# A change to a kernel

A Trainium2 kernel in raw Bass. Each change is traced through the code before it is run; then its result is given, and at the end why.

## The inputs

The reference program's inputs, by name, type and shape:

~~~text
x: float32 [96, 512]
src: int32 [1536]
dst: int32 [1536]
edge_type_2: int32 [1536]
edge_type_8: int32 [1536]
edge_weight: float32 [1536]
L0_gnn_Wq: float32 [512, 512]
L0_gnn_Wk: float32 [512, 512]
L0_gnn_Wv: float32 [512, 512]
L0_gnn_bq: float32 [512]
L0_gnn_bk: float32 [512]
L0_gnn_bv: float32 [512]
L1_gnn_basis1: float32 [30, 512, 512]
L1_gnn_att1: float32 [2, 30]
L1_gnn_gate_w1: float32 [2, 512, 1]
L1_gnn_root1: float32 [512, 512]
L1_gnn_bias1: float32 [512]
L1_gnn_basis2: float32 [30, 512, 512]
L1_gnn_att2: float32 [2, 30]
L1_gnn_gate_w2: float32 [2, 512, 1]
L1_gnn_root2: float32 [512, 512]
L1_gnn_bias2: float32 [512]
L2_gnn_W1: float32 [512, 1024]
L2_gnn_a_src1: float32 [4, 256]
L2_gnn_a_dst1: float32 [4, 256]
L2_gnn_b1: float32 [1024]
L2_gnn_W2: float32 [1024, 1024]
L2_gnn_a_src2: float32 [4, 256]
L2_gnn_a_dst2: float32 [4, 256]
L2_gnn_b2: float32 [1024]
L2_gnn_Wfc: float32 [1024, 512]
L2_gnn_bfc: float32 [512]
L3_gnn_basis0: float32 [4, 512, 512]
L3_gnn_comp0: float32 [8, 4]
L3_gnn_bias0: float32 [512]
L3_gnn_loop0: float32 [512, 512]
L3_gnn_basis1: float32 [4, 512, 512]
L3_gnn_comp1: float32 [8, 4]
L3_gnn_bias1: float32 [512]
L3_gnn_loop1: float32 [512, 512]
~~~

## The kernel

This version passes the check below. Parts that the changes do not touch are left out, as marked.

~~~python
from contextlib import ExitStack
import concourse.bass as bass
from concourse import mybir
F32 = mybir.dt.float32
BF16 = mybir.dt.bfloat16
I32 = mybir.dt.int32
ALU = mybir.AluOpType
ACT = mybir.ActivationFunctionType
X = mybir.AxisListType.X
N = 96
D = 512
E = 1536
P = 128
EC = E // P
KC = D // P
HEADS, HD = 8, 64
NB, NR = 30, 2
BLOCKS = 4
BP = NB * BLOCKS
GROUPS, STEPS = 4, 4
TILE = BLOCKS * GROUPS * STEPS
TILES = D // TILE
HALVES = 2
SLOTS = 8
LOOP_TILES = SLOTS // HALVES
GH, GC = 4, 256
GD = GH * GC
ET, EB = 8, 4
EPS = 1e-5
ABSENT = -1e30
ROW_BV, ROW_L1B, ROW_B1, ROW_B2, ROW_BFC, ROW_L3B, ROW_A = 0, 1, 3, 5, 7, 8, 10
ROWS = 18
def gnn_blocks(nc, io, out):
    with ExitStack() as ctx:
        def sb(name, shape, dt=F32):
            return ctx.enter_context(nc.sbuf_tensor(name, shape, dt))
        def sem(name):
            return ctx.enter_context(nc.semaphore(name))
# ... lines 39 to 42 left out
        avec = early[0:N, :].rearrange("p (g f) -> p g f", g=4)
        late = sb("late", [P, KC * 5 * N + 128])
        root2 = late[:, 0:4 * D].rearrange("p (k f) -> p k f", k=KC)
        zT = late[:, 0:KC * 5 * N].rearrange("p (k f) -> p k f", k=KC)
        wqk = sb("wqk", [P, 2, KC, HD])
        mixed = sb("mixed", [N, NR, TILES * P])
        gat_h = mixed[:, 0, :]
        gat_o = mixed[:, 1, :]
# ... lines 51 to 55 left out
        hT = sb("hT", [P, 8, N])
        v = yT[0:N].rearrange("p t n -> p (t n)")[:, 0:D]
        qk = y_now[0:HD, 0:2, :]
        ident = sb("ident", [P, P])
        iota = sb("iota", [P, N])
        ones = sb("ones", [N, N])
        uniform = sb("uniform", [N, N])
        rows = sb("rows", [ROWS, D])
# ... lines 64 to 82 left out
        gat_count = sb("gat_count", [N, N])
        absent = sb("absent", [N, N])
        is_type = sb("is_type", [P, EC, ET])
        typed = sb("typed", [P, EC, EB, ET])
        coef = sb("coef", [P, EC, 2, EB])
        work = sb("work", [P, 2, 2 * EB * N])
        score = work[0:N, 0, 0:GH * N].rearrange("p (g s) -> p g s", g=GH)
        score2 = work[0:N, 0, GH * N:2 * GH * N].rearrange("p (g s) -> p g s", g=GH)
        alphaT = work[0:N, 1, 0:GH * N].rearrange("p (g s) -> p g s", g=GH)
        dot_out = [work[0:N, a, c:c + GC] for a, c in ((0, 0), (0, GH * N), (1, GH * N))]
        expand = work[0:2 * NR, 1, GH * N + GC:GH * N + GC + BP].rearrange("p (b k) -> p b k", b=NB)
        al = sb("al", [N, 2, GH])
        stat = sb("stat", [N, 32])
        z_exp = sb("z_exp", [N, NR])
        gate = sb("gate", [N, NR])
        bank = [ctx.enter_context(nc.psum_tensor(f"bank{i}", [P, D], F32)) for i in range(8)]
        W1 = ring[:, 0, :].rearrange("p (k f) -> p k f", k=4)
        W2 = ring[:, 1:3, :].rearrange("p s (k f) -> p (s k) f", k=4)
        Wfc = ring[:, 3, :].rearrange("p (k f) -> p k f", k=8)
        conv_w = [[ring[:, slot, c * 4 * D:(c + 1) * 4 * D].rearrange("p (k f) -> p k f", k=KC) for slot, c in at]
                  for at in (((4, 0), (4, 1), (5, 0), (5, 1), (6, 0)), ((7, 0), (7, 1), (0, 0), (0, 1), (6, 1)))]
        names = """x_in edges_in rel_in wqk_in wv_in bias_in bqk_in rows_in gate_in att_in etype_in weight_in comp_in
            root1_in root2_in w1_in w1b_in w2_in w2b_in wfc_in b0a_in b0b_in loops_in b1a_in b1b_in out_done
            ident_ready iota_ready consts_ready edges_float hots_ready hot0_ready
            half_free w_copied y_ready contracted
            counts_done rel_ready edge_mask gat_mask
            ln_stats ln_var ln_rstd ln_scaled h_ready hT_done hT_ready hT_high_done hT_high_ready
            qk_done qk_ready v_done v_ready scores_done masked max_ready exp_ready att_norm att_turned att_turned_ready
            attn_done x_ready
            expand_ready attp_done attp_ready block_ready attw_zero attw_ready gateT_done gateT_ready
            gates_done z_ready gate_p1 gate_ready mixed_zero mixed_ready yT_done yT_a yT_ready agg_started
            coef_steps coef_ready hot_c_ready hot_w_ready hot_w_used mix_ready
            avec_done avec_ready
            proj_a proj_b h_copied al_ready diag_ready e_done softmax_step s_masked s_exp alpha_ready alpha_done alphaT_ready
            gat_out_a gat_out_b gat_ready_a gat_ready_b
            fc_done zT_done zT_dve zT_act conv_done result_ready""".split()
        s = {n: sem(n) for n in names}
        half_in = [sem(f"half_in{i}") for i in range(SLOTS)]
        block = ctx.enter_context(nc.Block())
        def row(ap):
            return ap.rearrange("(a f) -> a f", a=1)
        def chunked(w):
            return w.rearrange("(k p) f -> p k f", p=P)
        BN, MEAN, VAR, VAR_EPS, RSTD, NEG_MAX, EXP_SUM, EXP_RCP, NEG_HALF = 0, 6, 7, 10, 11, 8, 9, 12, 16
        GAT_MAX, GAT_SUM, GAT_RCP = 20, 24, 28
        def pick(r, of=ROWS):
            return ident[0:of, r:r + 1].broadcast_to([of, N])
        def rstd_pow(pool, n):
            pool.wait_ge(s["consts_ready"], 1)
            pool.wait_ge(s["ln_var"], n)
            nc.gpsimd.tensor_tensor(stat[:, RSTD:RSTD + 1], stat[:, VAR_EPS:VAR_EPS + 1],
                                    stat[:, NEG_HALF:NEG_HALF + 1], ALU.pow).then_inc(s["ln_rstd"], 1)
        def copy_hT_high(act, n):
            act.wait_ge(s["hT_high_done"], n)
            nc.scalar.copy(hT[:, 4:8, :], bank[4][:, 0:4 * N].rearrange("p (k n) -> p k n", k=4)
                           ).then_inc(s["hT_high_ready"], 1)
        def edge_coefficients(dve):
            dve.wait_ge(s["etype_in"], 16)
            dve.wait_ge(s["comp_in"], 32)
            dve.wait_ge(s["weight_in"], 16)
            nc.vector.tensor_copy(edge_f[:, 3, :], edge_i[:, 3, :]).then_inc(s["coef_steps"], 1)
            dve.wait_ge(s["coef_steps"], 1)
            nc.vector.tensor_tensor(is_type[:], edge_f[:, 3, :].unsqueeze(2).broadcast_to([P, EC, ET]),
                                    iota[:, 0:ET].unsqueeze(1).broadcast_to([P, EC, ET]), ALU.is_equal
                                    ).then_inc(s["coef_steps"], 1)
            dve.wait_ge(s["coef_steps"], 2)
            for layer in range(2):
                nc.vector.tensor_tensor(
                    typed[:], is_type[:].unsqueeze(2).broadcast_to([P, EC, EB, ET]),
                    comp[:, layer, :].rearrange("p (t b) -> p b t", t=ET).unsqueeze(1).broadcast_to([P, EC, EB, ET]),
                    ALU.mult).then_inc(s["coef_steps"], 1)
                dve.wait_ge(s["coef_steps"], 3 + 2 * layer)
                nc.vector.tensor_reduce(coef[:, :, layer, :], typed[:], X, ALU.add).then_inc(s["coef_steps"], 1)
                dve.wait_ge(s["coef_steps"], 4 + 2 * layer)
            both = coef[:].rearrange("p e l b -> p e (l b)")
            nc.vector.tensor_tensor(both, both, weight[:].unsqueeze(2).broadcast_to([P, EC, 2 * EB]), ALU.mult
                                    ).then_inc(s["coef_ready"], 1)
        def gat_softmax(dve, g):
            def step(ins, n):
                ins.then_inc(s["softmax_step"], 1)
                dve.wait_ge(s["softmax_step"], 7 * g + n)
            def per_head(ap):
                return ap.unsqueeze(2).broadcast_to([N, GH, N])
            def every_head(ap):
                return ap.unsqueeze(1).broadcast_to([N, GH, N])
            dve.wait_ge(s["e_done"], g + 1)
            step(nc.vector.tensor_tensor(score, bank[5][0:N, 0:GH * N].rearrange("p (g n) -> p g n", g=GH),
                                         per_head(al[:, 1, :]), ALU.add), 1)
            step(nc.vector.scalar_tensor_tensor(out=score2, in0=score, scalar=0.2, in1=score,
                                                op0=ALU.mult, op1=ALU.max), 2)
            step(nc.vector.tensor_tensor(score, score2, every_head(absent[:]), ALU.add), 3)
            step(nc.vector.tensor_reduce(stat[:, GAT_MAX:GAT_MAX + GH], score, X, ALU.max), 4)
            nc.vector.tensor_tensor(score, score, per_head(stat[:, GAT_MAX:GAT_MAX + GH]), ALU.subtract
                                    ).then_inc(s["s_masked"], 1)
            dve.wait_ge(s["s_exp"], g + 1)
            step(nc.vector.tensor_tensor(score2, score2, every_head(gat_count[:]), ALU.mult), 5)
            step(nc.vector.tensor_reduce(stat[:, GAT_SUM:GAT_SUM + GH], score2, X, ALU.add), 6)
            step(nc.vector.reciprocal(stat[:, GAT_RCP:GAT_RCP + GH], stat[:, GAT_SUM:GAT_SUM + GH]), 7)
            nc.vector.tensor_tensor(score2, score2, per_head(stat[:, GAT_RCP:GAT_RCP + GH]), ALU.mult
                                    ).then_inc(s["alpha_ready"], 1)
        def basis_tile(pe, layer, it, u):
            for half in range(HALVES):
                slot = HALVES * u + half
                pe.wait_ge(half_in[slot], it * 16 + (layer * TILES // LOOP_TILES + 1) * 16)
                for step in range(STEPS // HALVES):
                    q = half * (STEPS // HALVES) + step
                    for j in range(GROUPS):
                        c = (j * (STEPS // HALVES) + step) * D
                        mm = nc.tensor.matmul(bank[u % 2][32 * j:32 * j + 32, :],
                                              att_w[:, layer, q * 32:(q + 1) * 32], ring[0:BP, slot, c:c + D],
                                              start=(q == 0), stop=(q == STEPS - 1))
                mm.then_inc(s["half_free"], 1)
            mm_tile = it * LOOP_TILES + (layer * TILES + u + 1)
            pe.wait_ge(s["w_copied"], mm_tile)
            pe.wait_ge(s["y_ready"], mm_tile)
            nc.tensor.matmul(bank[2][0:N, :], y_now[:, u, :], w_sb[:, u % 2, :], start=False, stop=True,
                             skip_group_check=True).then_inc(s["contracted"], 1)
        def open_edge_mixes(pe):
            pe.wait_ge(s["yT_ready"], 2)
            for n in range(2):
                nc.tensor.matmul(bank[6 + n][0:N, 0:EB * N], ident[0:1, 1:N + 1],
                                 ones[0:1, :].unsqueeze(1).broadcast_to([1, EB, N]), start=True, stop=True,
                                 skip_group_check=True)
        def edge_mix(pe, c, b):
            pe.wait_ge(s["hot_c_ready"], c + 1)
            pe.wait_ge(s["hot_w_ready"], c + 1)
            for n in range(2):
                mm = nc.tensor.matmul(bank[6 + n][0:N, 0:EB * N], src_c[:, b, :],
                                      work[:, b, n * EB * N:(n + 1) * EB * N], start=False, stop=True,
                                      skip_group_check=True)
            mm.then_inc(s["hot_w_used"], 1)
        def gat_vectors(pe):
            pe.wait_ge(s["rows_in"], 16 * 9)
            for g in range(8):
                if g >= 2:
                    pe.wait_ge(s["avec_ready"], g - 1)
                nc.tensor.matmul(bank[4 + g % 2][0:N, :], pick(ROW_A + g), rows[:], start=True, stop=True
                                 ).then_inc(s["avec_done"], 1)
            pe.wait_ge(s["avec_ready"], 8)
        def gat_transposes(pe, g):
            def turn(source, first, to, done):
                for k in range(4):
                    c = (first + k) * P
                    mm = nc.tensor.transpose(to[:, k * N:(k + 1) * N], source[:, c:c + P], ident[0:N, 0:N])
                mm.then_inc(s[done], 1)
            if g == 0:
                pe.wait_ge(s["h_ready"], 4)
                turn(h, 0, bank[3], "hT_done")
            else:
                pe.wait_ge(s["gat_ready_a"], g)
                turn(gat_o, 0, bank[3], "hT_done")
                pe.wait_ge(s["gat_ready_b"], g)
                turn(gat_o, 4, bank[4], "hT_high_done")
            pe.wait_ge(s["hT_ready"], 4 + g)
        def late_loads(sp):
            sp.dma_start(edge_i[:, 3, :], io["edge_type_8"].rearrange("(p c) -> p c", p=P)).then_inc(s["etype_in"], 16)
            sp.dma_start(weight[:], io["edge_weight"].rearrange("(p c) -> p c", p=P)).then_inc(s["weight_in"], 16)
            for layer in range(2):
                sp.dma_start(comp[:, layer, :], io[f"L3_gnn_comp{layer}"].rearrange("t b -> (t b)").partition_broadcast(P)
                              ).then_inc(s["comp_in"], 16)
            single = ((ROW_BFC, "L2_gnn_bfc"), (ROW_L3B, "L3_gnn_bias0"), (ROW_L3B + 1, "L3_gnn_bias1"))
            double = ((ROW_B1, io["L2_gnn_b1"]), (ROW_B2, io["L2_gnn_b2"]))
            avecs = [io[f"L2_gnn_{n}"].rearrange("g c -> (g c)") for n in ("a_src1", "a_dst1", "a_src2", "a_dst2")]
            for r, name in single:
                sp.dma_start(rows[r:r + 1, :], row(io[name])).then_inc(s["rows_in"], 16)
            for r, ap in double + tuple((ROW_A + 2 * n, a) for n, a in enumerate(avecs)):
                sp.dma_start(rows[r:r + 2, :], ap.rearrange("(a f) -> a f", a=2)).then_inc(s["rows_in"], 16)
            sp.dma_start(root2, chunked(io["L1_gnn_root2"])).then_inc(s["root2_in"], 16)
        @block.sync
        def _(sp):
# ... lines 253 to 272 left out
            def slot_free(slot):
                sp.wait_ge(s["half_free"], 2 * TILES * HALVES + slot + 1)
# ... lines 275 to 284 left out
            def bases(to, basis, b):
                return sp.dma_start(to, basis[b:b + 2].rearrange("b (k p) f -> p (b k) f", p=P))
# ... lines 287 to 292 left out
            sp.dma_start(conv_w[1][4], chunked(io["L3_gnn_loop1"])).then_inc(s["loops_in"], 16)
            slot_free(7)
            bases(ring[:, 7, :].rearrange("p (c f) -> p c f", c=8), io["L3_gnn_basis1"], 0).then_inc(s["b1a_in"], 16)
            sp.wait_ge(s["proj_b"], 1)
            bases(ring[:, 0, :].rearrange("p (c f) -> p c f", c=8), io["L3_gnn_basis1"], 2).then_inc(s["b1b_in"], 16)
            sp.wait_ge(s["result_ready"], 1)
            sp.dma_start(out, x[:]).then_inc(s["out_done"], 16)
            sp.wait_ge(s["out_done"], 16)
        @block.gpsimd
        def _(pool):
            nc.gpsimd.memset(stat[0:1, 13:14], 0.0).then_inc(s["half_free"], SLOTS)
            nc.gpsimd.memset(stat[0:1, 14:15], 0.0).then_inc(s["contracted"], LOOP_TILES)
            nc.gpsimd.memset(stat[0:1, 15:16], 0.0).then_inc(s["hot_w_used"], 2)
            nc.gpsimd.iota(iota[:], [[1, N]], base=0, channel_multiplier=0,
# ... lines 307 to 332 left out
        def _(act):
# ... lines 334 to 348 left out
            for layer in range(2):
                act.wait_ge(s["gates_done"], layer + 1)
                nc.scalar.activation(z_exp[:], bank[4][0:N, 0:NR], ACT.Exp, scale=-1.0).then_inc(s["z_ready"], 1)
                act.wait_ge(s["yT_done"], 2 * layer + 1)
                if layer:
                    act.wait_ge(s["y_ready"], TILES)
                nc.scalar.copy(yT[:, 0:4, :], bank[5][:, 0:4 * N].rearrange("p (t n) -> p t n", t=4)
                               ).then_inc(s["yT_a"], 1)
                with act.Fori(0, TILES // LOOP_TILES) as it:
                    for u in range(LOOP_TILES):
                        act.wait_ge(s["half_free"], it * SLOTS + (SLOTS + HALVES * (layer * TILES + u + 1)))
                        nc.scalar.copy(w_sb[:, u % 2, :], bank[u % 2][:]).then_inc(s["w_copied"], 1)
                if layer == 0:
                    for g in range(8):
                        act.wait_ge(s["avec_done"], g + 1)
                        nc.scalar.copy(avec[:, g // 2, (g % 2) * D:(g % 2 + 1) * D], bank[4 + g % 2][0:N, :]
                                       ).then_inc(s["avec_ready"], 1)
            for g in range(2):
                if g == 1:
                    copy_hT_high(act, 1)
                act.wait_ge(s["proj_a"], g + 1)
                nc.scalar.copy(gat_h[:, 0:D], bank[0][0:N, :]).then_inc(s["h_copied"], 1)
                act.wait_ge(s["proj_b"], g + 1)
                nc.scalar.copy(gat_h[:, D:GD], bank[1][0:N, :]).then_inc(s["h_copied"], 1)
                act.wait_ge(s["s_masked"], g + 1)
                nc.scalar.activation(score2, score, ACT.Exp).then_inc(s["s_exp"], 1)
                act.wait_ge(s["gat_out_b"], g + 1)
                nc.scalar.activation(gat_o[:, D:GD], bank[2][0:N, :], ACT.Relu).then_inc(s["gat_ready_b"], 1)
            copy_hT_high(act, 2)
            for layer in range(2):
                for k in (1, 3):
                    act.wait_ge(s["zT_done"], layer * KC + k + 1)
                    nc.scalar.copy(zT[:, k, :], bank[3 + k][:, 0:5 * N]).then_inc(s["zT_act"], 1)
        @block.vector
        def _(dve):
            def layer_norm(n):
                nc.vector.bn_stats(stat[:, BN:BN + 6], x[:]).then_inc(s["ln_stats"], 1)
                dve.wait_ge(s["ln_stats"], 2 * n - 1)
                nc.vector.bn_aggr(stat[:, MEAN:MEAN + 2], stat[:, BN:BN + 6]).then_inc(s["ln_stats"], 1)
                dve.wait_ge(s["ln_stats"], 2 * n)
                nc.vector.tensor_scalar(stat[:, VAR_EPS:VAR_EPS + 1], stat[:, VAR:VAR + 1], EPS, None, ALU.add
                                        ).then_inc(s["ln_var"], 1)
                dve.wait_ge(s["ln_rstd"], n)
                nc.vector.tensor_scalar(h[:], x[:], stat[:, MEAN:MEAN + 1], stat[:, RSTD:RSTD + 1], ALU.subtract, ALU.mult
                                        ).then_inc(s["ln_scaled"], 1)
                dve.wait_ge(s["ln_scaled"], n)
                nc.vector.tensor_scalar(h[:], h[:], 0.0, None, ALU.max).then_inc(s["h_ready"], 1)
            def copy_hT(n):
                dve.wait_ge(s["hT_done"], n)
                nc.vector.tensor_copy(hT[:, 0:4, :], bank[3][:, 0:4 * N].rearrange("p (k n) -> p k n", k=4)
                                      ).then_inc(s["hT_ready"], 1)
            dve.wait_ge(s["x_in"], 16)
            layer_norm(1)
# ... lines 402 to 467 left out
            for layer in range(2):
# ... lines 469 to 493 left out
                if layer == 0:
                    nc.vector.tensor_scalar(h[:], bank[2][0:N, :], 0.0, None, ALU.max).then_inc(s["h_ready"], 1)
                else:
                    nc.vector.tensor_tensor(x[:], x[:], bank[2][0:N, :], ALU.add).then_inc(s["x_ready"], 1)
                    dve.wait_ge(s["x_ready"], 2)
                    layer_norm(3)
            for g in range(2):
                copy_hT(4 + g)
                if g == 0:
                    for n in range(2):
                        dve.wait_ge(s["hot_w_used"], 2 + EC)
                        nc.vector.tensor_copy(mix3[:, n, 0:EB * N], bank[6 + n][0:N, 0:EB * N]).then_inc(s["mix_ready"], 1)
                        nc.vector.tensor_copy(mix3[:, n, EB * N:], ident[0:N, 0:N]).then_inc(s["mix_ready"], 1)
                for half in range(2):
                    dve.wait_ge(s["h_copied"], 2 * g + half + 1)
                    dve.wait_ge(s["avec_ready"], 8)
                    for head in (2 * half, 2 * half + 1):
                        for n in range(2):
                            cols = slice(head * GC, (head + 1) * GC)
                            dot = 2 * head + n
                            if dot >= len(dot_out):
                                dve.wait_ge(s["al_ready"], 8 * g + dot - len(dot_out) + 1)
                            nc.vector.tensor_tensor_reduce(
                                out=dot_out[dot % len(dot_out)], in0=gat_h[:, cols], in1=avec[:, 2 * g + n, cols], scale=1.0, scalar=0.0,
                                op0=ALU.mult, op1=ALU.add, accum_out=al[:, n, head:head + 1]).then_inc(s["al_ready"], 1)
                dve.wait_ge(s["al_ready"], 8 * (g + 1))
                nc.vector.tensor_tensor(score, ident[0:N, 0:N].unsqueeze(1).broadcast_to([N, GH, N]),
                                        al[:, 0, :].unsqueeze(2).broadcast_to([N, GH, N]), ALU.mult
                                        ).then_inc(s["diag_ready"], 1)
                gat_softmax(dve, g)
                dve.wait_ge(s["alpha_done"], g + 1)
                nc.vector.tensor_copy(alphaT, bank[6][0:N, 0:GH * N].rearrange("p (g n) -> p g n", g=GH)
                                      ).then_inc(s["alphaT_ready"], 1)
                dve.wait_ge(s["gat_out_a"], g + 1)
                nc.vector.tensor_scalar(gat_o[:, 0:D], bank[7][0:N, :], 0.0, None, ALU.max).then_inc(s["gat_ready_a"], 1)
            copy_hT(6)
            dve.wait_ge(s["fc_done"], 1)
            nc.vector.tensor_tensor(x[:], x[:], bank[0][0:N, :], ALU.add).then_inc(s["x_ready"], 1)
            dve.wait_ge(s["x_ready"], 3)
            layer_norm(4)
# ... lines 534 to 539 left out
                    nc.vector.tensor_scalar(h[:], bank[7][0:N, :], 0.0, None, ALU.max).then_inc(s["h_ready"], 1)
# ... lines 541 to 543 left out
        def _(pe):
            def transposes(source, n, to, done):
                for k in range(4):
                    c = (n + k) * P
                    mm = nc.tensor.transpose(to[:, k * N:(k + 1) * N], source[:, c:c + P], ident[0:N, 0:N])
                mm.then_inc(s[done], 1)
# ... lines 550 to 592 left out
            for layer in range(2):
# ... lines 594 to 614 left out
                for t in range(TILES):
# ... lines 616 to 619 left out
                    if t % 4 == 3:
                        mm.then_inc(s["yT_done"], 1)
                pe.wait_ge(s["attw_ready"], 4)
                if layer:
                    open_edge_mixes(pe)
                rounds = TILES // LOOP_TILES
                with pe.Fori(0, rounds) as it:
                    for u in range(LOOP_TILES):
                        basis_tile(pe, layer, it, u)
                        if layer:
                            for n in range(EC // rounds * u // LOOP_TILES, EC // rounds * (u + 1) // LOOP_TILES):
                                edge_mix(pe, it * (EC // rounds) + n, n % 2)
            for g in range(2):
                chunks = 4 * (g + 1)
                gat_transposes(pe, g)
                W = (W1, W2)[g]
                for half in range(2):
                    if half == 0:
                        pe.wait_ge(s[("w1_in", "w2_in")[g]], 16)
                    for k in range(chunks):
                        if k == 4 and half == 0:
                            pe.wait_ge(s["hT_high_ready"], 1)
                            pe.wait_ge(s["w2b_in"], 16)
                        if k == 0 and half == 1 and g == 0:
                            pe.wait_ge(s["w1b_in"], 16)
                        mm = nc.tensor.matmul(bank[half][0:N, :], hT[:, k, :], W[:, k, half * D:(half + 1) * D],
                                              start=(k == 0), stop=(k == chunks - 1))
                    mm.then_inc(s[("proj_a", "proj_b")[half]], 1)
                if g == 0:
                    pe.wait_ge(s["mix_ready"], 4)
                for half, ps in enumerate((bank[7], bank[2])):
                    nc.tensor.matmul(ps[0:N, :], pick((ROW_B1, ROW_B2)[g] + half), rows[:], start=True, stop=False)
                pe.wait_ge(s["diag_ready"], g + 1)
                nc.tensor.matmul(bank[5][0:N, 0:GH * N], ones[:], score.rearrange("p g n -> p (g n)"),
                                 start=True, stop=True).then_inc(s["e_done"], 1)
                pe.wait_ge(s["alpha_ready"], g + 1)
                for head in range(GH):
                    mm = nc.tensor.transpose(bank[6][0:N, head * N:(head + 1) * N], score2[:, head, :], ident[0:N, 0:N])
                mm.then_inc(s["alpha_done"], 1)
                pe.wait_ge(s["alphaT_ready"], g + 1)
                for head in range(GH):
                    ps = (bank[7], bank[2])[head // 2]
                    c = head % 2 * GC
                    mm = nc.tensor.matmul(ps[0:N, c:c + GC], alphaT[:, head, :], gat_h[:, head * GC:(head + 1) * GC],
                                          start=False, stop=(head % 2 == 1))
                    if head % 2:
                        mm.then_inc(s[("gat_out_a", "gat_out_b")[head // 2]], 1)
            gat_transposes(pe, 2)
            nc.tensor.matmul(bank[0][0:N, :], pick(ROW_BFC), rows[:], start=True, stop=False)
            pe.wait_ge(s["wfc_in"], 16)
            for k in range(8):
                if k == 4:
                    pe.wait_ge(s["hT_high_ready"], 2)
                mm = nc.tensor.matmul(bank[0][0:N, :], hT[:, k, :], Wfc[:, k, :], start=False, stop=(k == 7))
            mm.then_inc(s["fc_done"], 1)
            for layer in range(2):
                ps = (bank[7], bank[2])[layer]
                nc.tensor.matmul(ps[0:N, :], pick(ROW_L3B + layer), rows[:], start=True, stop=False)
                pe.wait_ge(s["h_ready"], 5 + layer)
                pe.wait_ge(s["mix_ready"], 4)
                for k in range(KC):
                    nc.tensor.matmul(bank[3 + k][:, 0:5 * N], h[:, k * P:(k + 1) * P], mix3[:, layer, :],
                                     start=True, stop=True).then_inc(s["zT_done"], 1)
                for name in (("b0a_in", "b0b_in"), ("b1a_in", "b1b_in"))[layer]:
                    pe.wait_ge(s[name], 16)
# ... lines 685 to 691 left out
_OUTS = [((N, D), "float32")]
def kernel(**inputs):
# ... lines 694 to 699 left out
    for name in inputs:
        a = _np.ascontiguousarray(inputs[name])
        arrays[f"in_{name}_dram"] = a
        io[name] = nc.dram_tensor(f"in_{name}_dram", a.shape, _mybir.dt.from_np(a.dtype), kind="ExternalInput").ap()
    shape, dtype = _OUTS[0]
    result = nc.dram_tensor("out_0_dram", shape, _mybir.dt.from_np(_np.dtype(dtype)), kind="ExternalOutput").ap()
# ... lines 706 to 709 left out
~~~

## The check

Each version is built for the chip and then run in the instruction-level simulator with its race detector on. The run must end, and the outputs must be finite and agree with the reference within bounds. A version can fail by a data race, a semaphore race, a deadlock, NaN or inf, wrong values, a read of memory that it has not written, or a refusal by the build. The simulator fills memory that was never written with NaN and refuses most reads of bytes that still belong to an earlier tile. The race detector takes semaphore waits and drains, with what follows from them, as order. Queue order serves between TensorE's matmuls and transposes, except in the row-tile case below; on another engine it does not order a compute instruction's write after an earlier compute instruction's read, whatever the distance. It also counts as data races, when nothing orders them, two engines on one PSUM bank and 32-partition quadrant, reads included; two matmuls from different row tiles of one tiling mode into one bank and quadrant; and two Pool instructions in which different Q7 cores both read or both write the same 16 partitions, the cores being counted from each operand's start partition. A wait on an engine's compute instruction covers its earlier compute instructions. Most reads of SBUF or PSUM bytes last written under another tensor's name are refused, padding included.

## Change 1, to the kernel above

~~~diff
--- before.py
+++ after.py
@@ -43,6 +43,7 @@
         avec = early[0:N, :].rearrange("p (g f) -> p g f", g=4)
         late = sb("late", [P, KC * 5 * N + 128])
         root2 = late[:, 0:4 * D].rearrange("p (k f) -> p k f", k=KC)
+        bvec = late[0:N, :].rearrange("p (g f) -> p g f", g=2)
         zT = late[:, 0:KC * 5 * N].rearrange("p (k f) -> p k f", k=KC)
         wqk = sb("wqk", [P, 2, KC, HD])
         mixed = sb("mixed", [N, NR, TILES * P])
@@ -89,7 +90,7 @@
         score = work[0:N, 0, 0:GH * N].rearrange("p (g s) -> p g s", g=GH)
         score2 = work[0:N, 0, GH * N:2 * GH * N].rearrange("p (g s) -> p g s", g=GH)
         alphaT = work[0:N, 1, 0:GH * N].rearrange("p (g s) -> p g s", g=GH)
-        dot_out = [work[0:N, a, c:c + GC] for a, c in ((0, 0), (0, GH * N), (1, GH * N))]
+        dot_out = [work[0:N, 1, GH * N:GH * N + GC], typed[0:N].rearrange("p e b t -> p (e b t)")[:, 0:GC]]
         expand = work[0:2 * NR, 1, GH * N + GC:GH * N + GC + BP].rearrange("p (b k) -> p b k", b=NB)
         al = sb("al", [N, 2, GH])
         stat = sb("stat", [N, 32])
@@ -106,15 +107,16 @@
             ident_ready iota_ready consts_ready edges_float hots_ready hot0_ready
             half_free w_copied y_ready contracted
             counts_done rel_ready edge_mask gat_mask
-            ln_stats ln_var ln_rstd ln_scaled h_ready hT_done hT_ready hT_high_done hT_high_ready
+            ln_stats ln_var ln_rstd ln_centred h_ready hT_done hT_ready low_done low_ready high_done high_ready
             qk_done qk_ready v_done v_ready scores_done masked max_ready exp_ready att_norm att_turned att_turned_ready
             attn_done x_ready
             expand_ready attp_done attp_ready block_ready attw_zero attw_ready gateT_done gateT_ready
             gates_done z_ready gate_p1 gate_ready mixed_zero mixed_ready yT_done yT_a yT_ready agg_started
             coef_steps coef_ready hot_c_ready hot_w_ready hot_w_used mix_ready
             avec_done avec_ready
-            proj_a proj_b h_copied al_ready diag_ready e_done softmax_step s_masked s_exp alpha_ready alpha_done alphaT_ready
-            gat_out_a gat_out_b gat_ready_a gat_ready_b
+            bvec_done bvec_ready proj_done src_dots dst_dots diag_ready e_done softmax_step s_masked s_exp
+            gat_h_ready alpha_ready alpha_sum gat_rcp alpha_turned alphaT_ready
+            gat_out gat_low_ready gat_h2_ready gat_h3_ready
             fc_done zT_done zT_dve zT_act conv_done result_ready""".split()
         s = {n: sem(n) for n in names}
         half_in = [sem(f"half_in{i}") for i in range(SLOTS)]
@@ -132,10 +134,17 @@
             pool.wait_ge(s["ln_var"], n)
             nc.gpsimd.tensor_tensor(stat[:, RSTD:RSTD + 1], stat[:, VAR_EPS:VAR_EPS + 1],
                                     stat[:, NEG_HALF:NEG_HALF + 1], ALU.pow).then_inc(s["ln_rstd"], 1)
-        def copy_hT_high(act, n):
-            act.wait_ge(s["hT_high_done"], n)
-            nc.scalar.copy(hT[:, 4:8, :], bank[4][:, 0:4 * N].rearrange("p (k n) -> p k n", k=4)
-                           ).then_inc(s["hT_high_ready"], 1)
+        def copy_low(act, g):
+            act.wait_ge(s["low_done"], g + 1)
+            nc.scalar.copy(hT[:, 0:4, :], bank[3][:, 0:4 * N].rearrange("p (k n) -> p k n", k=4)
+                           ).then_inc(s["low_ready"], 1)
+        def evacuate(engine, head):
+            to = gat_o[:, head * GC:(head + 1) * GC]
+            ps = (bank[4], bank[4], bank[4], bank[5])[head][0:N, head % 2 * GC:(head % 2 + 1) * GC]
+            scale = stat[:, GAT_RCP + head:GAT_RCP + head + 1]
+            if engine is nc.scalar:
+                return engine.activation(to, ps, ACT.Relu, scale=scale)
+            return engine.tensor_scalar(to, ps, scale, 0.0, ALU.mult, ALU.max)
         def edge_coefficients(dve):
             dve.wait_ge(s["etype_in"], 16)
             dve.wait_ge(s["comp_in"], 32)
@@ -157,29 +166,62 @@
             both = coef[:].rearrange("p e l b -> p e (l b)")
             nc.vector.tensor_tensor(both, both, weight[:].unsqueeze(2).broadcast_to([P, EC, 2 * EB]), ALU.mult
                                     ).then_inc(s["coef_ready"], 1)
-        def gat_softmax(dve, g):
-            def step(ins, n):
+        def gat_softmax(dve, g, half):
+            n = 2 * g + half + 1
+            heads = slice(2 * half, 2 * half + 2)
+            sc, sc2 = score[:, heads, :], score2[:, heads, :]
+            def step(ins, k):
                 ins.then_inc(s["softmax_step"], 1)
-                dve.wait_ge(s["softmax_step"], 7 * g + n)
+                dve.wait_ge(s["softmax_step"], 4 * (n - 1) + k)
             def per_head(ap):
-                return ap.unsqueeze(2).broadcast_to([N, GH, N])
+                return ap.unsqueeze(2).broadcast_to([N, 2, N])
             def every_head(ap):
-                return ap.unsqueeze(1).broadcast_to([N, GH, N])
-            dve.wait_ge(s["e_done"], g + 1)
-            step(nc.vector.tensor_tensor(score, bank[5][0:N, 0:GH * N].rearrange("p (g n) -> p g n", g=GH),
-                                         per_head(al[:, 1, :]), ALU.add), 1)
-            step(nc.vector.scalar_tensor_tensor(out=score2, in0=score, scalar=0.2, in1=score,
-                                                op0=ALU.mult, op1=ALU.max), 2)
-            step(nc.vector.tensor_tensor(score, score2, every_head(absent[:]), ALU.add), 3)
-            step(nc.vector.tensor_reduce(stat[:, GAT_MAX:GAT_MAX + GH], score, X, ALU.max), 4)
-            nc.vector.tensor_tensor(score, score, per_head(stat[:, GAT_MAX:GAT_MAX + GH]), ALU.subtract
-                                    ).then_inc(s["s_masked"], 1)
-            dve.wait_ge(s["s_exp"], g + 1)
-            step(nc.vector.tensor_tensor(score2, score2, every_head(gat_count[:]), ALU.mult), 5)
-            step(nc.vector.tensor_reduce(stat[:, GAT_SUM:GAT_SUM + GH], score2, X, ALU.add), 6)
-            step(nc.vector.reciprocal(stat[:, GAT_RCP:GAT_RCP + GH], stat[:, GAT_SUM:GAT_SUM + GH]), 7)
-            nc.vector.tensor_tensor(score2, score2, per_head(stat[:, GAT_RCP:GAT_RCP + GH]), ALU.mult
-                                    ).then_inc(s["alpha_ready"], 1)
+                return ap.unsqueeze(1).broadcast_to([N, 2, N])
+            def dots(side, done):
+                for head in (2 * half, 2 * half + 1):
+                    nc.vector.tensor_tensor_reduce(
+                        out=dot_out[head % 2], in0=gat_bank(g, half)[0:N, head % 2 * GC:(head % 2 + 1) * GC],
+                        in1=avec[:, 2 * g + side, head * GC:(head + 1) * GC], scale=1.0, scalar=0.0,
+                        op0=ALU.mult, op1=ALU.add, accum_out=al[:, side, head:head + 1]).then_inc(s[done], 1)
+            def sum_up(m):
+                pair = slice(2 * ((m - 1) % 2), 2 * ((m - 1) % 2) + 2)
+                cols = slice(pair.start, pair.stop)
+                dve.wait_ge(s["alpha_ready"], m)
+                nc.vector.tensor_reduce(stat[:, GAT_SUM + cols.start:GAT_SUM + cols.stop], score2[:, pair, :], X, ALU.add
+                                        ).then_inc(s["alpha_sum"], 1)
+                dve.wait_ge(s["alpha_sum"], m)
+                nc.vector.reciprocal(stat[:, GAT_RCP + cols.start:GAT_RCP + cols.stop],
+                                     stat[:, GAT_SUM + cols.start:GAT_SUM + cols.stop]).then_inc(s["gat_rcp"], 1)
+            dve.wait_ge(s["avec_ready"], 8)
+            dve.wait_ge(s["bvec_ready"], 4)
+            dve.wait_ge(s["proj_done"], n)
+            if n > 1:
+                dve.wait_ge(s["dst_dots"], 2 * (n - 1))
+            dots(0, "src_dots")
+            dve.wait_ge(s["src_dots"], 2 * n)
+            nc.vector.tensor_tensor(sc, every_head(ident[0:N, 0:N]), per_head(al[:, 0, heads]), ALU.mult
+                                    ).then_inc(s["diag_ready"], 1)
+            dots(1, "dst_dots")
+            if half:
+                sum_up(n - 1)
+            dve.wait_ge(s["dst_dots"], 2 * n)
+            dve.wait_ge(s["e_done"], n)
+            step(nc.vector.tensor_tensor(sc, bank[5][0:N, 2 * half * N:(2 * half + 2) * N].rearrange("p (g n) -> p g n", g=2),
+                                         per_head(al[:, 1, heads]), ALU.add), 1)
+            step(nc.vector.scalar_tensor_tensor(out=sc2, in0=sc, scalar=0.2, in1=sc, op0=ALU.mult, op1=ALU.max), 2)
+            step(nc.vector.tensor_tensor(sc, sc2, every_head(absent[:]), ALU.add), 3)
+            gat_max = stat[:, GAT_MAX + heads.start:GAT_MAX + heads.stop]
+            step(nc.vector.tensor_reduce(gat_max, sc, X, ALU.max), 4)
+            nc.vector.tensor_tensor(sc, sc, per_head(gat_max), ALU.subtract).then_inc(s["s_masked"], 1)
+            cols = slice(half * D, (half + 1) * D)
+            nc.vector.tensor_tensor(gat_h[:, cols], gat_bank(g, half)[0:N, :], bvec[:, g, cols], ALU.add
+                                    ).then_inc(s["gat_h_ready"], 1)
+            dve.wait_ge(s["s_exp"], n)
+            nc.vector.tensor_tensor(sc2, sc2, every_head(gat_count[:]), ALU.mult).then_inc(s["alpha_ready"], 1)
+            if half:
+                sum_up(n)
+        def gat_bank(g, half):
+            return bank[((0, 1), (7, 2))[g][half]]
         def basis_tile(pe, layer, it, u):
             for half in range(HALVES):
                 slot = HALVES * u + half
@@ -219,21 +261,12 @@
                 nc.tensor.matmul(bank[4 + g % 2][0:N, :], pick(ROW_A + g), rows[:], start=True, stop=True
                                  ).then_inc(s["avec_done"], 1)
             pe.wait_ge(s["avec_ready"], 8)
-        def gat_transposes(pe, g):
-            def turn(source, first, to, done):
-                for k in range(4):
-                    c = (first + k) * P
-                    mm = nc.tensor.transpose(to[:, k * N:(k + 1) * N], source[:, c:c + P], ident[0:N, 0:N])
-                mm.then_inc(s[done], 1)
-            if g == 0:
-                pe.wait_ge(s["h_ready"], 4)
-                turn(h, 0, bank[3], "hT_done")
-            else:
-                pe.wait_ge(s["gat_ready_a"], g)
-                turn(gat_o, 0, bank[3], "hT_done")
-                pe.wait_ge(s["gat_ready_b"], g)
-                turn(gat_o, 4, bank[4], "hT_high_done")
-            pe.wait_ge(s["hT_ready"], 4 + g)
+        def gat_biases(pe):
+            for g in range(4):
+                if g >= 2:
+                    pe.wait_ge(s["bvec_ready"], g - 1)
+                nc.tensor.matmul(bank[3 + g % 2][0:N, :], pick(ROW_B1 + g), rows[:], start=True, stop=True
+                                 ).then_inc(s["bvec_done"], 1)
         def late_loads(sp):
             sp.dma_start(edge_i[:, 3, :], io["edge_type_8"].rearrange("(p c) -> p c", p=P)).then_inc(s["etype_in"], 16)
             sp.dma_start(weight[:], io["edge_weight"].rearrange("(p c) -> p c", p=P)).then_inc(s["weight_in"], 16)
@@ -293,7 +326,7 @@
             sp.dma_start(conv_w[1][4], chunked(io["L3_gnn_loop1"])).then_inc(s["loops_in"], 16)
             slot_free(7)
             bases(ring[:, 7, :].rearrange("p (c f) -> p c f", c=8), io["L3_gnn_basis1"], 0).then_inc(s["b1a_in"], 16)
-            sp.wait_ge(s["proj_b"], 1)
+            sp.wait_ge(s["proj_done"], 2)
             bases(ring[:, 0, :].rearrange("p (c f) -> p c f", c=8), io["L3_gnn_basis1"], 2).then_inc(s["b1b_in"], 16)
             sp.wait_ge(s["result_ready"], 1)
             sp.dma_start(out, x[:]).then_inc(s["out_done"], 16)
@@ -354,6 +387,11 @@
                     act.wait_ge(s["y_ready"], TILES)
                 nc.scalar.copy(yT[:, 0:4, :], bank[5][:, 0:4 * N].rearrange("p (t n) -> p t n", t=4)
                                ).then_inc(s["yT_a"], 1)
+                if layer:
+                    for g in range(4):
+                        act.wait_ge(s["bvec_done"], g + 1)
+                        nc.scalar.copy(bvec[:, g // 2, (g % 2) * D:(g % 2 + 1) * D], bank[3 + g % 2][0:N, :]
+                                       ).then_inc(s["bvec_ready"], 1)
                 with act.Fori(0, TILES // LOOP_TILES) as it:
                     for u in range(LOOP_TILES):
                         act.wait_ge(s["half_free"], it * SLOTS + (SLOTS + HALVES * (layer * TILES + u + 1)))
@@ -364,17 +402,25 @@
                         nc.scalar.copy(avec[:, g // 2, (g % 2) * D:(g % 2 + 1) * D], bank[4 + g % 2][0:N, :]
                                        ).then_inc(s["avec_ready"], 1)
             for g in range(2):
-                if g == 1:
-                    copy_hT_high(act, 1)
-                act.wait_ge(s["proj_a"], g + 1)
-                nc.scalar.copy(gat_h[:, 0:D], bank[0][0:N, :]).then_inc(s["h_copied"], 1)
-                act.wait_ge(s["proj_b"], g + 1)
-                nc.scalar.copy(gat_h[:, D:GD], bank[1][0:N, :]).then_inc(s["h_copied"], 1)
-                act.wait_ge(s["s_masked"], g + 1)
-                nc.scalar.activation(score2, score, ACT.Exp).then_inc(s["s_exp"], 1)
-                act.wait_ge(s["gat_out_b"], g + 1)
-                nc.scalar.activation(gat_o[:, D:GD], bank[2][0:N, :], ACT.Relu).then_inc(s["gat_ready_b"], 1)
-            copy_hT_high(act, 2)
+                for half in range(2):
+                    n = 2 * g + half + 1
+                    heads = slice(2 * half, 2 * half + 2)
+                    act.wait_ge(s["s_masked"], n)
+                    nc.scalar.activation(score2[:, heads, :], score[:, heads, :], ACT.Exp).then_inc(s["s_exp"], 1)
+                    if half:
+                        copy_low(act, g)
+                    act.wait_ge(s["alpha_turned"], n)
+                    nc.scalar.copy(alphaT[:, heads, :],
+                                   bank[6][0:N, 2 * half * N:(2 * half + 2) * N].rearrange("p (g n) -> p g n", g=2)
+                                   ).then_inc(s["alphaT_ready"], 1)
+                    act.wait_ge(s["gat_rcp"], n)
+                    if half == 0:
+                        act.wait_ge(s["gat_out"], 3 * g + 1)
+                        for head in (0, 1):
+                            evacuate(nc.scalar, head).then_inc(s["gat_low_ready"], 1)
+                    else:
+                        act.wait_ge(s["gat_out"], 3 * g + 3)
+                        evacuate(nc.scalar, 3).then_inc(s["gat_h3_ready"], 1)
             for layer in range(2):
                 for k in (1, 3):
                     act.wait_ge(s["zT_done"], layer * KC + k + 1)
@@ -388,11 +434,11 @@
                 dve.wait_ge(s["ln_stats"], 2 * n)
                 nc.vector.tensor_scalar(stat[:, VAR_EPS:VAR_EPS + 1], stat[:, VAR:VAR + 1], EPS, None, ALU.add
                                         ).then_inc(s["ln_var"], 1)
+                nc.vector.tensor_scalar(h[:], x[:], stat[:, MEAN:MEAN + 1], 0.0, ALU.subtract, ALU.max
+                                        ).then_inc(s["ln_centred"], 1)
+                dve.wait_ge(s["ln_centred"], n)
                 dve.wait_ge(s["ln_rstd"], n)
-                nc.vector.tensor_scalar(h[:], x[:], stat[:, MEAN:MEAN + 1], stat[:, RSTD:RSTD + 1], ALU.subtract, ALU.mult
-                                        ).then_inc(s["ln_scaled"], 1)
-                dve.wait_ge(s["ln_scaled"], n)
-                nc.vector.tensor_scalar(h[:], h[:], 0.0, None, ALU.max).then_inc(s["h_ready"], 1)
+                nc.vector.tensor_scalar(h[:], h[:], stat[:, RSTD:RSTD + 1], None, ALU.mult).then_inc(s["h_ready"], 1)
             def copy_hT(n):
                 dve.wait_ge(s["hT_done"], n)
                 nc.vector.tensor_copy(hT[:, 0:4, :], bank[3][:, 0:4 * N].rearrange("p (k n) -> p k n", k=4)
@@ -498,35 +544,19 @@
                     dve.wait_ge(s["x_ready"], 2)
                     layer_norm(3)
             for g in range(2):
-                copy_hT(4 + g)
                 if g == 0:
+                    copy_hT(4)
                     for n in range(2):
                         dve.wait_ge(s["hot_w_used"], 2 + EC)
                         nc.vector.tensor_copy(mix3[:, n, 0:EB * N], bank[6 + n][0:N, 0:EB * N]).then_inc(s["mix_ready"], 1)
                         nc.vector.tensor_copy(mix3[:, n, EB * N:], ident[0:N, 0:N]).then_inc(s["mix_ready"], 1)
                 for half in range(2):
-                    dve.wait_ge(s["h_copied"], 2 * g + half + 1)
-                    dve.wait_ge(s["avec_ready"], 8)
-                    for head in (2 * half, 2 * half + 1):
-                        for n in range(2):
-                            cols = slice(head * GC, (head + 1) * GC)
-                            dot = 2 * head + n
-                            if dot >= len(dot_out):
-                                dve.wait_ge(s["al_ready"], 8 * g + dot - len(dot_out) + 1)
-                            nc.vector.tensor_tensor_reduce(
-                                out=dot_out[dot % len(dot_out)], in0=gat_h[:, cols], in1=avec[:, 2 * g + n, cols], scale=1.0, scalar=0.0,
-                                op0=ALU.mult, op1=ALU.add, accum_out=al[:, n, head:head + 1]).then_inc(s["al_ready"], 1)
-                dve.wait_ge(s["al_ready"], 8 * (g + 1))
-                nc.vector.tensor_tensor(score, ident[0:N, 0:N].unsqueeze(1).broadcast_to([N, GH, N]),
-                                        al[:, 0, :].unsqueeze(2).broadcast_to([N, GH, N]), ALU.mult
-                                        ).then_inc(s["diag_ready"], 1)
-                gat_softmax(dve, g)
-                dve.wait_ge(s["alpha_done"], g + 1)
-                nc.vector.tensor_copy(alphaT, bank[6][0:N, 0:GH * N].rearrange("p (g n) -> p g n", g=GH)
-                                      ).then_inc(s["alphaT_ready"], 1)
-                dve.wait_ge(s["gat_out_a"], g + 1)
-                nc.vector.tensor_scalar(gat_o[:, 0:D], bank[7][0:N, :], 0.0, None, ALU.max).then_inc(s["gat_ready_a"], 1)
-            copy_hT(6)
+                    gat_softmax(dve, g, half)
+                dve.wait_ge(s["gat_out"], 3 * g + 2)
+                evacuate(nc.vector, 2).then_inc(s["gat_h2_ready"], 1)
+                dve.wait_ge(s["high_done"], g + 1)
+                nc.vector.tensor_copy(hT[:, 4:8, :], bank[3][:, 0:4 * N].rearrange("p (k n) -> p k n", k=4)
+                                      ).then_inc(s["high_ready"], 1)
             dve.wait_ge(s["fc_done"], 1)
             nc.vector.tensor_tensor(x[:], x[:], bank[0][0:N, :], ALU.add).then_inc(s["x_ready"], 1)
             dve.wait_ge(s["x_ready"], 3)
@@ -621,6 +651,7 @@
                         mm.then_inc(s["yT_done"], 1)
                 pe.wait_ge(s["attw_ready"], 4)
                 if layer:
+                    gat_biases(pe)
                     open_edge_mixes(pe)
                 rounds = TILES // LOOP_TILES
                 with pe.Fori(0, rounds) as it:
@@ -629,49 +660,83 @@
                         if layer:
                             for n in range(EC // rounds * u // LOOP_TILES, EC // rounds * (u + 1) // LOOP_TILES):
                                 edge_mix(pe, it * (EC // rounds) + n, n % 2)
+            def proj(g, half, ks, first, last):
+                W = (W1, W2)[g]
+                for k in ks:
+                    mm = nc.tensor.matmul(gat_bank(g, half)[0:N, :], hT[:, k, :], W[:, k, half * D:(half + 1) * D],
+                                          start=(k == first), stop=(k == last))
+                if ks[-1] == last:
+                    mm.then_inc(s["proj_done"], 1)
+            def fc(ks):
+                for k in ks:
+                    mm = nc.tensor.matmul(bank[0][0:N, :], hT[:, k, :], Wfc[:, k, :], start=False, stop=(k == 7))
+                if ks[-1] == 7:
+                    mm.then_inc(s["fc_done"], 1)
+            def source_scores(g, half):
+                n = 2 * g + half + 1
+                pe.wait_ge(s["diag_ready"], n)
+                nc.tensor.matmul(bank[5][0:N, 2 * half * N:(2 * half + 2) * N], ones[:],
+                                 score[:, 2 * half:2 * half + 2, :].rearrange("p g n -> p (g n)"),
+                                 start=True, stop=True).then_inc(s["e_done"], 1)
+            def turn_weights(g, half):
+                pe.wait_ge(s["alpha_ready"], 2 * g + half + 1)
+                for head in (2 * half, 2 * half + 1):
+                    mm = nc.tensor.transpose(bank[6][0:N, head * N:(head + 1) * N], score2[:, head, :], ident[0:N, 0:N])
+                mm.then_inc(s["alpha_turned"], 1)
+            def weigh(g, half):
+                pe.wait_ge(s["alphaT_ready"], 2 * g + half + 1)
+                pe.wait_ge(s["gat_h_ready"], 2 * g + half + 1)
+                if half:
+                    pe.wait_ge(s["gat_low_ready"], 2 * (g + 1))
+                for head in (2 * half, 2 * half + 1):
+                    ps = (bank[4], bank[4], bank[4], bank[5])[head]
+                    mm = nc.tensor.matmul(ps[0:N, head % 2 * GC:(head % 2 + 1) * GC], alphaT[:, head, :],
+                                          gat_h[:, head * GC:(head + 1) * GC], start=True, stop=True)
+                    if head:
+                        mm.then_inc(s["gat_out"], 1)
+            pe.wait_ge(s["h_ready"], 4)
+            transposes(h, 0, bank[3], "hT_done")
+            pe.wait_ge(s["hT_ready"], 4)
+            pe.wait_ge(s["w1_in"], 16)
+            proj(0, 0, range(0, 4), 0, 3)
+            pe.wait_ge(s["w1b_in"], 16)
+            proj(0, 1, range(0, 2), 0, 3)
+            source_scores(0, 0)
+            proj(0, 1, range(2, 4), 0, 3)
             for g in range(2):
-                chunks = 4 * (g + 1)
-                gat_transposes(pe, g)
-                W = (W1, W2)[g]
-                for half in range(2):
-                    if half == 0:
-                        pe.wait_ge(s[("w1_in", "w2_in")[g]], 16)
-                    for k in range(chunks):
-                        if k == 4 and half == 0:
-                            pe.wait_ge(s["hT_high_ready"], 1)
-                            pe.wait_ge(s["w2b_in"], 16)
-                        if k == 0 and half == 1 and g == 0:
-                            pe.wait_ge(s["w1b_in"], 16)
-                        mm = nc.tensor.matmul(bank[half][0:N, :], hT[:, k, :], W[:, k, half * D:(half + 1) * D],
-                                              start=(k == 0), stop=(k == chunks - 1))
-                    mm.then_inc(s[("proj_a", "proj_b")[half]], 1)
+                turn_weights(g, 0)
+                source_scores(g, 1)
+                weigh(g, 0)
+                pe.wait_ge(s["gat_low_ready"], 2 * (g + 1))
+                transposes(gat_o, 0, bank[3], "low_done")
+                if g:
+                    nc.tensor.matmul(bank[0][0:N, :], pick(ROW_BFC), rows[:], start=True, stop=False)
+                turn_weights(g, 1)
+                pe.wait_ge(s["low_ready"], g + 1)
                 if g == 0:
+                    pe.wait_ge(s["w2_in"], 16)
                     pe.wait_ge(s["mix_ready"], 4)
-                for half, ps in enumerate((bank[7], bank[2])):
-                    nc.tensor.matmul(ps[0:N, :], pick((ROW_B1, ROW_B2)[g] + half), rows[:], start=True, stop=False)
-                pe.wait_ge(s["diag_ready"], g + 1)
-                nc.tensor.matmul(bank[5][0:N, 0:GH * N], ones[:], score.rearrange("p g n -> p (g n)"),
-                                 start=True, stop=True).then_inc(s["e_done"], 1)
-                pe.wait_ge(s["alpha_ready"], g + 1)
-                for head in range(GH):
-                    mm = nc.tensor.transpose(bank[6][0:N, head * N:(head + 1) * N], score2[:, head, :], ident[0:N, 0:N])
-                mm.then_inc(s["alpha_done"], 1)
-                pe.wait_ge(s["alphaT_ready"], g + 1)
-                for head in range(GH):
-                    ps = (bank[7], bank[2])[head // 2]
-                    c = head % 2 * GC
-                    mm = nc.tensor.matmul(ps[0:N, c:c + GC], alphaT[:, head, :], gat_h[:, head * GC:(head + 1) * GC],
-                                          start=False, stop=(head % 2 == 1))
-                    if head % 2:
-                        mm.then_inc(s[("gat_out_a", "gat_out_b")[head // 2]], 1)
-            gat_transposes(pe, 2)
-            nc.tensor.matmul(bank[0][0:N, :], pick(ROW_BFC), rows[:], start=True, stop=False)
-            pe.wait_ge(s["wfc_in"], 16)
-            for k in range(8):
-                if k == 4:
-                    pe.wait_ge(s["hT_high_ready"], 2)
-                mm = nc.tensor.matmul(bank[0][0:N, :], hT[:, k, :], Wfc[:, k, :], start=False, stop=(k == 7))
-            mm.then_inc(s["fc_done"], 1)
+                    proj(1, 0, range(0, 1), 0, 7)
+                else:
+                    pe.wait_ge(s["wfc_in"], 16)
+                    fc(range(0, 1))
+                weigh(g, 1)
+                if g == 0:
+                    proj(1, 0, range(1, 4), 0, 7)
+                else:
+                    fc(range(1, 4))
+                pe.wait_ge(s["gat_h2_ready"], g + 1)
+                pe.wait_ge(s["gat_h3_ready"], g + 1)
+                transposes(gat_o, 4, bank[3], "high_done")
+                pe.wait_ge(s["high_ready"], g + 1)
+                if g == 0:
+                    pe.wait_ge(s["w2b_in"], 16)
+                    proj(1, 0, range(4, 8), 0, 7)
+                    proj(1, 1, range(0, 4), 0, 7)
+                    source_scores(1, 0)
+                    proj(1, 1, range(4, 8), 0, 7)
+                else:
+                    fc(range(4, 8))
             for layer in range(2):
                 ps = (bank[7], bank[2])[layer]
                 nc.tensor.matmul(ps[0:N, :], pick(ROW_L3B + layer), rows[:], start=True, stop=False)
~~~

### Trace

1. The hunks in diff order:
- `bvec` is a new view of `late` with 2 x 1024 columns on 96 partitions.
- `dot_out` shrinks to two buffers, one in `work` row 1 and one in `typed`.
- The semaphore names are exchanged.
- `copy_low` and `evacuate` replace `copy_hT_high`; they touch banks 3, 4, 5, `hT`, `gat_o` and `stat`.
- `gat_softmax` becomes per half, with `dots`, `sum_up` and `gat_bank` (banks 0, 1, 7, 2).
- `gat_biases` replaces `gat_transposes` and uses banks 3 and 4.
- The SP wait becomes `proj_done` 2.
- ScalarE gains the `bvec` copies and a new per-half loop.
- `layer_norm` subtracts and clamps first, then scales.
- The VectorE GAT loop is shorter and calls `gat_softmax`, then evacuates head 2 and copies the high `hT`.
- TensorE calls `gat_biases` in layer 1 and has a new interleaved GAT schedule.

2. Shapes. `late` has 4*5*96+128 = 2048 columns, so `g=2` gives 1024 each. `typed` holds EC*EB*ET = 12*4*8 = 384 floats per partition, so 0:256 fits. `work[0:N, 1, 384:640]` lies inside 768 and beside `alphaT` (0:384). No SBUF is added. `tensor_tensor_reduce` now takes `in0` from PSUM and `in1` from SBUF. The Trainium skill's PSUM page allows VectorE one PSUM tensor input, so it is legal.

3. `bvec` bytes. Does a copy overwrite `root2` while it is still needed? ScalarE waits `bvec_done`, which is raised on TensorE after the yT matmuls of layer 1. The root matmul itself is in left-out lines, so its place is not shown. The later `zT` writes follow `zT_done`, which follows `h_ready` 5, which follows the last `bvec` read. Rows 3 to 6 go to `bvec[g//2]` halves in order, which matches B1, B1+1, B2, B2+1. Bank 3 is rewritten at g=2 after `bvec_ready` 1, and bank 4 at g=3 after `bvec_ready` 2. The last copies precede ScalarE's `w_copied`, which `basis_tile` waits for. These close.

4. `layer_norm`. With a positive rstd, max(x-m,0)*r equals max((x-m)*r,0). The in-place scale waits `ln_centred` n and `ln_rstd` n. The next `bn_aggr` rewrites MEAN after `ln_centred` of the previous call. Pool writes only the RSTD column. Values and order hold.

5. Counts on `proj_done`. (0,0) ends at k=3, giving 1; (0,1) in two parts gives 2; (1,0) ends at k=7, giving 3; (1,1) gives 4. VectorE waits for n = 2g+half+1, which matches. SP overwrites ring slot 0 after 2, when both W1 halves have been read.

6. `dots`, first trip, n=1. `dots(0)` writes both `dot_out` buffers and `al[:,0,0:2]`; `dve.wait_ge(s["src_dots"], 2 * n)` orders the diagonal and the rewriting in `dots(1)`. At n=2 the wait on `dst_dots` 2 precedes the reuse. For n=3 the rewriting of `al[:,0,0:2]` follows the diagonal read through `e_done` 1. This holds.

7. Bank 5. `source_scores(g,1)` writes columns 192:384 after `turn_weights(g,0)` waited `alpha_ready`, so VectorE has finished reading half 0. Head 3 goes to columns 256:512 after `alphaT_ready` n, later than VectorE's step 1 of that half. `source_scores(1,0)` follows `gat_h3_ready` 1. No conflict appears.

8. Banks 4, 6 and 3. Head 2 reuses bank 4 columns 0:256 after `gat_low_ready` 2(g+1). ScalarE then reads bank 5 while VectorE reads bank 4, and TensorE writes bank 4 again only after `gat_h2_ready`. Bank 6 half 1 is written after `weigh(g,0)` waited `alphaT_ready`, and the mixes were copied before `alpha_ready` 1. Bank 3 alternates through `hT_ready`, `low_ready` and `high_ready`. These close too.

9. Deadlock, g=0. VectorE n=1 raises `diag_ready` 1; TensorE raises `e_done` 1 between the two parts of `proj(0,1)`; VectorE raises `s_masked` 1; ScalarE raises `s_exp` 1; VectorE raises `alpha_ready` 1. VectorE at n=2 raises `diag_ready` 2 and `gat_rcp` 1. TensorE turns, scores and weighs, giving `gat_out` 1. ScalarE evacuates heads 0 and 1 (`gat_low_ready` 2), then exp 2, then `copy_low` after `low_done` 1. VectorE raises `alpha_ready` 2; `alpha_turned` 2, `alphaT_ready` 2 and `gat_out` 2 and 3 follow. No cycle. For g=1 the counts are n=3,4 and `gat_out` 4, 5, 6, which match `3 * g + 1`, `+ 2`, `+ 3`.

10. `gat_rcp` readers. The writer is `nc.vector.reciprocal(stat[:, GAT_RCP + cols.start:...]).then_inc(s["gat_rcp"], 1)`. ScalarE waits `gat_rcp` n before `evacuate(nc.scalar, ...)`. What orders VectorE's own reader? After `sum_up(n)` for half 1, which writes `stat` columns 30:32, the next VectorE lines are `dve.wait_ge(s["gat_out"], 3 * g + 2)` and `evacuate(nc.vector, 2)`, whose scalar operand is `stat[:, 30:31]`.

11. Does `gat_out` 2 imply `gat_rcp` 2? It is raised by the head 2 matmul in `weigh(0,1)`. That waited `alphaT_ready` 2, `gat_h_ready` 2 and `gat_low_ready` 2.
- `gat_h_ready` 2 is raised before the `alpha_ready` multiply.
- `alphaT_ready` 2 comes from a ScalarE copy issued before `act.wait_ge(s["gat_rcp"], n)` with n=2. It follows `alpha_turned` 2, hence `alpha_ready` 2, which is raised before `sum_up(2)`.
- `gat_low_ready` 2 carries only `gat_rcp` 1, the columns 28:30.
- The other TensorE waits before it, `low_ready` 1, `w2_in` and `mix_ready`, carry nothing later from VectorE.

Inside `sum_up(2)` the waits are `alpha_ready` 2 and `alpha_sum` 2, both before the reciprocal. So no semaphore orders the reciprocal's write before the scalar read.

12. Does VectorE queue order serve? The Trainium skill's VectorE page says the pipeline DRAIN does not make a same-engine read-after-write safe, and names a [P,1] statistic used as the next op's scalar as read stale. The check takes only semaphore waits and explicit drains there. The pair recurs at g=1 with `gat_out` 5. The suspicion stands.

13. Remaining places. `high_done` g+1 covers earlier `hT[:,4:8]` reads. `gat_o` low is rewritten at g=1 after `copy_low` waited `low_done` 1. GAT_SUM columns 26:28 are rewritten at g=1 after `high_done` 1, behind `gat_h3_ready` 1 and so `gat_rcp` 2. Nothing else is open.

14. Weighing. One fault is found: VectorE reads `stat[:, 30:31]` in `evacuate(nc.vector, 2)` with no wait on `gat_rcp`. It lacks order on every schedule, even if the value arrives in time. No build refusal, deadlock or wrong count precedes it. The forecast is a data race on `stat`.

Verdict before the run: it fails with a data race (chance of passing: 5 in 100).

### Result

The version failed with a data race.

~~~text
RaceCondition: Single-core race (core 0)
READ(stat) without proper synchronization with prior op WRITE(stat) which is DVE instruction #120, but this READ is only synchronized with DVE instructions through #119.
Prior Instruction I-781 : DVE Reciprocal wait:S[alpha_sum]>=2 out=[dt.float32@stat_set+30:[[32, 96], [1, 2]]] in=[dt.float32@stat_set+26:[[32, 96], [1, 2]]]  update:S[gat_rcp]++1
Current Instruction I-783 : DVE TensorScalarPtr wait:S[gat_out]>=2 out=[dt.float32@mixed_set+1536:[[2048, 96], [1, 256]]] in=[dt.float32@bank4_set:[[512, 96], [1, 256]], dt.float32@stat_set+30:[[32, 96], [1, 1]], 0] op0=AluOpType.mult reverse0=False op1=AluOpType.max reverse1=False apply_transpose=False is_tensor_scalar_addr=False is_scalar_tensor_tensor=False is_tensor_tensor_scan=False negate_second_output=False  update:S[gat_h2_ready]++1
~~~

## Trying a fix

Steps 10 to 12 found it: I-781 is the reciprocal of `sum_up(2)`, writing `stat` 30:32, and I-783 is `evacuate(nc.vector, 2)`, reading column 30 behind `gat_out` 2 alone. VectorE needs its own `gat_rcp` wait, as ScalarE already has for both its evacuations.

~~~diff
--- before.py
+++ after.py
@@ -553,4 +553,5 @@
                 for half in range(2):
                     gat_softmax(dve, g, half)
+                dve.wait_ge(s["gat_rcp"], 2 * (g + 1))
                 dve.wait_ge(s["gat_out"], 3 * g + 2)
                 evacuate(nc.vector, 2).then_inc(s["gat_h2_ready"], 1)
~~~

`gat_rcp` rises once per `sum_up`: it stands at 2 after the second half of g=0 and at 4 after that of g=1, so `2 * (g + 1)` names exactly the reciprocal that wrote column 30. That instruction is already issued before the wait and needs only `alpha_sum`, so no cycle arises. The remaining risk is a second fault in the g=1 pass or the final layers, which the stopped run may not have reached; the printed waits there appear to close. Chance of passing: 90 in 100.

The patched version passed the check.

The run confirms that the `gat_rcp` wait closes the race and that no further fault shows under the check; the patched version was not run on a chip. The patch cures the fault with no more order than that read needs, and gives up no part of the change. "both its evacuations" miscounts: per group ScalarE calls `evacuate` for heads 0, 1 and 3, three calls behind two `gat_rcp` waits.

## Why change 1 failed

The deciding rule is on the Trainium skill's VectorE page: DRAIN does not make a same-engine read-after-write safe, and a [P,1] statistic used as the next op's scalar was measured stale. Before the change, `step(..., 7)` made VectorE wait for the reciprocal before the multiply that read it. Whether this pair would go stale on a chip was not tried: the `gat_out` wait stands between the two instructions, but it does not guarantee that the reciprocal has finished.

The trace in hindsight. The forecast was right. Step 11 decided it, by following every wait behind `gat_out` 2 and finding that none carries `gat_rcp` 2; step 10 had already named column 30. Step 3 rested partly on left-out lines, since the root matmul that reads `root2` is not printed. The patched version passed with only the `gat_rcp` wait added, so the check raises nothing against the `bvec` overlay, the new sharing of banks 3, 4 and 5, or the semaphore counts of steps 5 and 9. The repeat at g=1 that step 12 foresaw is covered by the same added line, which then asks for `gat_rcp` 4.

To carry over. When a VectorE instruction reads what an earlier VectorE instruction wrote, a per-partition scalar included, check that some wait or explicit drain covers the writer. A wait on another engine's result may descend from an instruction issued before that writer.
